# A change to a kernel

A Trainium2 kernel in Tile. Each change is traced through the code before it is run; then its result is given, and at the end why.

## The kernel

This version passes the check below.

~~~python
from contextlib import ExitStack
import concourse.bass as bass
import concourse.tile as tile
from concourse import bass_utils, mybir
from concourse.masks import make_identity
from concourse._compat import with_exitstack
F32 = mybir.dt.float32
I32 = mybir.dt.int32
F32R = mybir.dt.float32r
BF = mybir.dt.bfloat16
AF = mybir.ActivationFunctionType
ALU = mybir.AluOpType
AX = mybir.AxisListType
PSUM = bass.MemoryType.PSUM
DRAM = bass.MemoryType.DRAM
NEG = -1.0e30
EPS = 1.0e-5
def weave(*lists):
    order = []
    for li, steps in enumerate(lists):
        n = len(steps)
        for i, s in enumerate(steps):
            order.append(((i + 0.5) / n, li, i, s))
    order.sort(key=lambda t: t[:3])
    for _, _, _, s in order:
        s()
@with_exitstack
def kernel_body(
    ctx: ExitStack,
    tc: tile.TileContext,
    x: bass.AP,
    w_dkv: bass.AP,
    w_uk: bass.AP,
    w_uv: bass.AP,
    w_uq: bass.AP,
    w_o: bass.AP,
    wqkv: bass.AP,
    q_scale: bass.AP,
    k_scale: bass.AP,
    wo: bass.AP,
    ln_g: bass.AP,
    ln_b: bass.AP,
    w1: bass.AP,
    b1: bass.AP,
    w2: bass.AP,
    b2: bass.AP,
    c: bass.AP,
    wmod: bass.AP,
    rope: bass.AP,
    out: bass.AP,
):
    nc = tc.nc
    B, T, D = x.shape
    assert T == 512 and D == 128
    DEPTH = wqkv.shape[0]
    NL = w_dkv.shape[1]
    NH, HD = 16, 8
    LH, LD = 8, 64
    INNER = LH * LD
    HID = w2.shape[1]
    NB = T // 128
    ASC = 1.0 / (HD ** 0.5)
    QKS = 8.0
    const = ctx.enter_context(tc.tile_pool(name="const", bufs=1))
    ps = ctx.enter_context(tc.tile_pool(name="ps", bufs=1, space=PSUM))
    dram = ctx.enter_context(tc.tile_pool(name="dram", bufs=1, space=DRAM))
    def pst(tag, bufs):
        return ps.tile([128, 512], F32, tag=tag, bufs=bufs, name=f"ps_{tag}")
    def ps_s():
        return pst("s", 3)
    def ps_e():
        return pst("e", 3)
    def ps_m():
        return pst("m", 2)
    EXP_SET = "natural_log_exp_and_others"
    nc.scalar.preload_act_table_set(EXP_SET)
    def rsqrt_steps(pool, v, shape, tag, eng):
        y = pool.tile(shape, F32, tag=tag + "y", bufs=2, name=tag + "y")
        t = pool.tile(shape, F32, tag=tag + "t", bufs=2, name=tag + "t")
        def s0():
            nc.scalar.activation(t, v, AF.Ln)
            nc.scalar.activation(y, t, AF.Exp, scale=-0.5)
        def s1():
            eng.tensor_tensor(t, y, y, ALU.mult)
        def s2():
            eng.scalar_tensor_tensor(t, t, -0.5, v, ALU.mult, ALU.mult)
        def s3():
            eng.scalar_tensor_tensor(y, t, 1.5, y, ALU.add, ALU.mult)
        return y, [s0, s1, s2, s3]
    ident = const.tile([128, 128], F32, name="ident")
    make_identity(nc, ident)
    identb = const.tile([128, 128], BF, name="identb")
    nc.vector.tensor_copy(identb, ident)
    maskd = const.tile([128, 128], BF, name="maskd")
    nc.gpsimd.memset(maskd, 0.0)
    nc.gpsimd.affine_select(
        maskd, maskd, pattern=[[-1, 128]], compare_op=ALU.is_ge, fill=NEG, base=0, channel_multiplier=1
    )
    masks = []
    for first in (False, True):
        m = const.tile([128, 4, 128], BF, name=f"maskl{int(first)}")
        nc.gpsimd.memset(m, 0.0)
        for half in range(2):
            mh = m[64 * half : 64 * half + 64]
            nc.gpsimd.affine_select(
                mh, mh, pattern=[[0, 4], [1, 128]], compare_op=ALU.is_ge, fill=NEG, base=0, channel_multiplier=-1
            )
            nc.gpsimd.affine_select(
                mh, mh, pattern=[[0, 4], [-1, 128]], compare_op=ALU.is_ge, fill=NEG, base=64, channel_multiplier=1
            )
        if first:
            nc.gpsimd.memset(m[0:64, :, 0:64], NEG)
        masks.append(m)
    ys = const.tile([128, B, T + 1], F32, name="ys")
    nc.vector.memset(ys[64:128, :, 0:1], 0.0)
    mod = const.tile([128, 5, B], F32, name="mod")
    x1d = dram.tile([B * NB, 128, D], F32, name="x1d")
    with tc.tile_pool(name="at", bufs=1) as at:
        wqp = at.tile([128, D], F32, name="wqp")
        wkp = at.tile([128, D], F32, name="wkp")
        wvp = at.tile([128, D], F32, name="wvp")
        wog = at.tile([128, B, D], F32, name="wog")
        with tc.tile_pool(name="prep", bufs=1) as pp:
            c_sb = pp.tile([B, D], F32, name="c_sb")
            nc.sync.dma_start(out=c_sb, in_=c)
            wm = pp.tile([128, 6 * D], F32, name="wm")
            nc.scalar.dma_start(out=wm, in_=wmod)
            wd = pp.tile([128, NL], F32, name="wd")
            nc.sync.dma_start(out=wd, in_=w_dkv)
            wuk = pp.tile([NL, D], F32, name="wuk")
            nc.sync.dma_start(out=wuk, in_=w_uk)
            wuv = pp.tile([NL, D], F32, name="wuv")
            nc.sync.dma_start(out=wuv, in_=w_uv)
            wuq = pp.tile([128, D], F32, name="wuq")
            nc.sync.dma_start(out=wuq, in_=w_uq)
            wo_sb = pp.tile([128, D], F32, name="wo_sb")
            nc.scalar.dma_start(out=wo_sb, in_=w_o)
            nc.vector.tensor_copy(
                wqp.rearrange("p (d h) -> p d h", h=NH), wuq.rearrange("p (h d) -> p d h", h=NH)
            )
            p = ps_m()
            nc.tensor.transpose(p[:NL, :128], wd, ident)
            wdT = pp.tile([NL, 128], F32, name="wdT")
            nc.vector.tensor_copy(wdT, p[:NL, :128])
            p = ps_m()
            nc.tensor.matmul(p[:, 0:128], lhsT=wdT, rhs=wuk, start=True, stop=True)
            nc.tensor.matmul(p[:, 128:256], lhsT=wdT, rhs=wuv, start=True, stop=True)
            nc.vector.tensor_copy(
                wkp.rearrange("p (d h) -> p d h", h=NH), p[:, 0:128].rearrange("p (h d) -> p d h", h=NH)
            )
            nc.scalar.copy(wvp, p[:, 128:256])
            e = pp.tile([B, D], F32, name="e")
            nc.scalar.activation(e, c_sb, AF.Exp, scale=-1.0)
            nc.vector.tensor_scalar(e, e, 1.0, None, ALU.add)
            nc.vector.reciprocal(e, e)
            nc.vector.tensor_tensor(e, e, c_sb, ALU.mult)
            p = ps_m()
            nc.tensor.transpose(p[:, :B], e, ident[:B, :B])
            scT = pp.tile([128, B], F32, name="scT")
            nc.vector.tensor_copy(scT, p[:, :B])
            p = ps_m()
            for j, ch in enumerate((1, 0, 4, 3, 5)):
                nc.tensor.matmul(
                    p[:, j * B : (j + 1) * B], lhsT=wm[:, ch * D : (ch + 1) * D], rhs=scT, start=True, stop=True
                )
            nc.vector.tensor_copy(mod, p[:, : 5 * B].rearrange("p (j b) -> p j b", j=5))
            for j in (0, 2):
                nc.vector.tensor_scalar(mod[:, j, :], mod[:, j, :], 1.0, None, ALU.add)
            def clamp(dst, src, tmp):
                nc.vector.tensor_scalar(tmp, src, 0.0, 2.0, ALU.is_ge, ALU.mult)
                nc.vector.scalar_tensor_tensor(dst, src, -1.0, src, ALU.mult, ALU.max)
                nc.vector.tensor_scalar(dst, dst, 0.25, None, ALU.max)
                nc.vector.scalar_tensor_tensor(dst, tmp, -1.0, dst, ALU.add, ALU.mult)
            gt = pp.tile([128, B], F32, name="gt")
            gs = pp.tile([128, B], F32, name="gs")
            nc.vector.tensor_copy(gs, mod[:, 4, :])
            clamp(mod[:, 4, :], gs, gt)
            p = ps_m()
            nc.tensor.matmul(p[:B, :D], lhsT=scT, rhs=wm[:, 2 * D : 3 * D], start=True, stop=True)
            ga = pp.tile([B, D], F32, name="ga")
            g0 = pp.tile([B, D], F32, name="g0")
            g1 = pp.tile([B, D], F32, name="g1")
            nc.vector.tensor_copy(g0, p[:B, :D])
            clamp(ga, g0, g1)
            gad = dram.tile([B, D], F32, name="gad")
            nc.sync.dma_start(out=gad, in_=ga)
            nc.sync.dma_start(out=wog, in_=gad.unsqueeze(0).to_broadcast([128, B, D]))
            nc.vector.tensor_tensor(wog, wog, wo_sb.unsqueeze(1).to_broadcast([128, B, D]), ALU.mult)
        NS = 5
        R0, R1 = 96, 99
        qst, kst = [], []
        for i in range(NS):
            q_ = at.tile([R1, 4, T], BF, name=f"qst{i}")
            k_ = at.tile([R1, 4, T], BF, name=f"kst{i}")
            nc.vector.memset(q_, 0.0)
            nc.vector.memset(k_[0:R0], 0.0)
            nc.gpsimd.memset(k_[R0:R1], 1.0)
            qst.append(q_)
            kst.append(k_)
        vau = []
        for i in range(2):
            v_ = at.tile([128, NB, NH * 9 + 24], F32, name=f"vau{i}")
            nc.gpsimd.memset(v_, 1.0)
            vau.append(v_)
        st = {}
        def load_x(b):
            t = at.tile([128, NB, D], F32, tag="xt", bufs=5, name="xt")
            nc.sync.dma_start(out=t, in_=x[b].rearrange("(n p) d -> p n d", p=128))
            st[b] = {"x": t}
        def lnorm(src, dst, eng=None):
            s6 = at.tile([128, NB, 6], F32, tag="s6", bufs=2, name="s6")
            mv = at.tile([128, NB, 2], F32, tag="mv", bufs=2, name="mv")
            ve = at.tile([128, NB], F32, tag="ve", bufs=2, name="ve")
            for n in range(NB):
                nc.vector.bn_stats(s6[:, n, :], src[:, n, :])
            for n in range(NB):
                nc.vector.bn_aggr(mv[:, n, :], s6[:, n, :])
            nc.vector.tensor_scalar(ve, mv[:, :, 1], EPS, None, ALU.add)
            rs, nwt = rsqrt_steps(at, ve, [128, NB], "rs", nc.vector)
            for f in nwt:
                f()
            for n in range(NB):
                nc.vector.tensor_scalar(
                    dst[:, n, :], src[:, n, :], mv[:, n, 0:1], rs[:, n : n + 1], ALU.subtract, ALU.mult
                )
        def stage_a(b):
            s = st[b]
            def a1():
                s["xn"] = at.tile([128, NB, D], F32, tag="xn", bufs=2, name="xn")
                lnorm(s["x"], s["xn"])
            def a2():
                p = ps_m()
                for n in range(NB):
                    nc.tensor.transpose(p[:, n * 128 : (n + 1) * 128], s["xn"][:, n, :], ident)
                h = at.tile([128, T], F32, tag="hT", bufs=2, name="hT")
                nc.scalar.activation(h, p, AF.Identity, scale=mod[:, 0, b : b + 1], bias=mod[:, 1, b : b + 1])
                s["h"] = h
            def proj(w, key):
                def f():
                    p = ps_m()
                    nc.tensor.matmul(p, lhsT=w, rhs=s["h"], start=True, stop=True)
                    sp = at.tile([128, 3, T], BF, tag=key, bufs=2, name=key)
                    r = at.tile([128, T], F32, tag="spl", bufs=3, name="spl")
                    nc.scalar.copy(sp[:, 0, :], p)
                    nc.vector.tensor_tensor(r, p, sp[:, 0, :], ALU.subtract)
                    nc.scalar.copy(sp[:, 1, :], r)
                    nc.gpsimd.tensor_tensor(sp[:, 2, :], r, sp[:, 1, :], ALU.subtract)
                    d = dram.tile([3, HD, NH, T], BF, tag=key + "d", bufs=3, name=key + "d")
                    nc.sync.dma_start(out=d.rearrange("s d h t -> (d h) s t"), in_=sp)
                    s[key] = d
                return f
            def vproj():
                p = ps_m()
                for n in range(NB):
                    nc.tensor.matmul(
                        p[:, n * 128 : (n + 1) * 128],
                        lhsT=s["h"][:, n * 128 : (n + 1) * 128],
                        rhs=wvp,
                        start=True,
                        stop=True,
                    )
                va = vau[b % 2][:, :, : NH * 9].rearrange("p n (h e) -> p n h e", e=9)
                for n in range(NB):
                    nc.scalar.copy(
                        va[:, n, :, 0:HD], p[:, n * 128 : (n + 1) * 128].rearrange("p (h d) -> p h d", d=HD)
                    )
            return [a1, a2, proj(wqp, "qd"), proj(wkp, "kd"), vproj]
        def load_stack(u):
            b, g = divmod(u, 4)
            qs, ks = qst[u % NS], kst[u % NS]
            qd, kd = st[b]["qd"], st[b]["kd"]
            hs = slice(4 * g, 4 * g + 4)
            for row, qi, ki in ((0, 0, 0), (8, 0, 1), (16, 1, 0), (24, 1, 1), (32, 0, 2), (40, 2, 0)):
                nc.sync.dma_start(out=qs[row : row + 8], in_=qd[qi, :, hs, :])
                nc.sync.dma_start(out=ks[row : row + 8], in_=kd[ki, :, hs, :])
        def stage_b(u):
            b, g = divmod(u, 4)
            s = st[b]
            qs, ks = qst[u % NS], kst[u % NS]
            steps = []
            def start():
                s["mx", g] = at.tile([128, NB, 4], F32, tag="mx", bufs=2, name="mx")
            steps.append(start)
            def mm(p, off, hl, qb):
                n = 128 * (qb + 1)
                nc.tensor.matmul(
                    p[:, off : off + n],
                    lhsT=qs[:R0, hl, qb * 128 : (qb + 1) * 128],
                    rhs=ks[:R0, hl, 0:n],
                    start=True,
                    stop=False,
                    skip_group_check=True,
                )
                nc.tensor.matmul(
                    p[:, off + n - 128 : off + n], lhsT=identb, rhs=maskd, start=False, stop=True, skip_group_check=True
                )
            def pair(h0):
                def f():
                    mx = s["mx", g]
                    for hl in (h0, h0 + 1):
                        p = ps_s()
                        mm(p, 0, hl, 3)
                        nc.vector.tensor_reduce(mx[:, 3, hl : hl + 1], p, AX.X, ALU.max)
                        p = ps_s()
                        mm(p, 0, hl, 2)
                        mm(p, 384, hl, 0)
                        nc.vector.tensor_reduce(mx[:, 2, hl : hl + 1], p[:, 0:384], AX.X, ALU.max)
                        nc.vector.tensor_reduce(mx[:, 0, hl : hl + 1], p[:, 384:512], AX.X, ALU.max)
                    p = ps_s()
                    mm(p, 0, h0, 1)
                    mm(p, 256, h0 + 1, 1)
                    nc.vector.tensor_reduce(
                        mx[:, 1, h0 : h0 + 2], p.rearrange("p (h k) -> p h k", h=2), AX.X, ALU.max
                    )
                return f
            steps += [pair(0), pair(2)]
            def fin():
                mx = s["mx", g]
                nm = at.tile([128, NB, 3, 4], BF, tag="nm", bufs=2, name="nm")
                r = at.tile([128, NB, 4], F32, tag="nmr", bufs=2, name="nmr")
                nc.vector.tensor_scalar(nm[:, :, 0, :], mx, -1.0, None, ALU.mult)
                nc.vector.scalar_tensor_tensor(r, mx, -1.0, nm[:, :, 0, :], ALU.mult, ALU.subtract)
                nc.vector.tensor_copy(nm[:, :, 1, :], r)
                nc.vector.tensor_tensor(nm[:, :, 2, :], r, nm[:, :, 1, :], ALU.subtract)
                p = ps_m()
                for n in range(NB):
                    nc.tensor.matmul(
                        p[:12, n * 128 : (n + 1) * 128],
                        lhsT=nm[:, n].rearrange("p s h -> p (s h)"),
                        rhs=identb,
                        start=True,
                        stop=True,
                    )
                nt = at.tile([12, T], BF, tag="nt", bufs=2, name="nt")
                nc.scalar.copy(nt, p[:12, :])
                d = dram.tile([3, 4, T], BF, tag="ntd", bufs=2, name="ntd")
                nc.sync.dma_start(out=d.rearrange("s h t -> (s h) t"), in_=nt)
                nc.sync.dma_start(out=qs[R0:R1], in_=d)
            steps.append(fin)
            return steps
        SEG = {0: (0, 512), 1: (512, 384), 3: (896, 128), 2: (1024, 256)}
        def stage_c(u):
            b, g = divmod(u, 4)
            s = st[b]
            qs, ks = qst[u % NS], kst[u % NS]
            va = vau[b % 2]
            pts = {}
            steps = []
            def head(hl):
                def f():
                    pt = at.tile([128, 1280], F32, tag="pt", bufs=8, name="pt")
                    pts[hl] = pt
                    def mm(p, off, kb):
                        nc.tensor.matmul(
                            p[:, off : off + T - 128 * kb],
                            lhsT=ks[:R1, hl, kb * 128 : (kb + 1) * 128],
                            rhs=qs[:R1, hl, kb * 128 : T],
                            start=True,
                            stop=True,
                            skip_group_check=True,
                        )
                    p = ps_e()
                    mm(p, 0, 0)
                    nc.scalar.activation(pt[:, 0:512], p, AF.Exp, scale=ASC)
                    p = ps_e()
                    mm(p, 0, 1)
                    mm(p, 384, 3)
                    nc.scalar.activation(pt[:, 512:1024], p, AF.Exp, scale=ASC)
                    p = ps_e()
                    mm(p, 0, 2)
                    nc.scalar.activation(pt[:, 1024:1280], p[:, :256], AF.Exp, scale=ASC)
                    for o, step in ((0, 512), (896, 128)):
                        v = pt[:, o : o + 2 * step].rearrange("p (s k) -> p s k", s=2)[:, :, 0:128]
                        nc.gpsimd.affine_select(
                            v, v, pattern=[[0, 2], [1, 128]], compare_op=ALU.is_ge, fill=0.0, base=0,
                            channel_multiplier=-1,
                        )
                return f
            def av():
                p = ps_m()
                for kb in range(NB):
                    off, n = SEG[kb]
                    for hl in range(4):
                        h = 4 * g + hl
                        nc.tensor.matmul(
                            p[32 * hl : 32 * hl + 32, kb * 128 : T],
                            lhsT=va[:, kb, h * 9 : h * 9 + 32],
                            rhs=pts[hl][:, off : off + n],
                            start=(kb == 0),
                            stop=(kb == NB - 1),
                            skip_group_check=True,
                        )
                if g == 0:
                    s["o"] = at.tile([128, 4, T], F32, tag="o", bufs=2, name="o")
                nc.scalar.copy(s["o"][:, g, :], p)
            return [head(0), head(1), head(2), head(3)], av
        def stage_d(b):
            s = st[b]
            def d1(n):
                def f():
                    p = ps_m()
                    for g in range(4):
                        nc.tensor.transpose(
                            p[:, g * 128 : (g + 1) * 128], s["o"][:, g, n * 128 : (n + 1) * 128], ident
                        )
                    pv = p.rearrange("p (h e) -> p h e", e=32)
                    rd = at.tile([128, NH], F32, tag="rd", bufs=2, name="rd")
                    nc.vector.reciprocal(rd, pv[:, :, HD])
                    if n == 0:
                        s["ctx"] = at.tile([128, NB, D], F32, tag="ctx", bufs=2, name="ctx")
                    nc.vector.tensor_tensor(
                        s["ctx"][:, n, :].rearrange("p (h d) -> p h d", d=HD),
                        pv[:, :, 0:HD],
                        rd.unsqueeze(2).to_broadcast([128, NH, HD]),
                        ALU.mult,
                    )
                return f
            def d2():
                p = ps_m()
                for n in range(NB):
                    nc.tensor.transpose(p[:, n * 128 : (n + 1) * 128], s["ctx"][:, n, :], ident)
                cT = at.tile([128, T], F32, tag="cT", bufs=2, name="cT")
                nc.scalar.copy(cT, p)
                s["cT"] = cT
            def d3():
                p = ps_m()
                for n in range(NB):
                    nc.tensor.matmul(
                        p[:, n * 128 : (n + 1) * 128],
                        lhsT=s["cT"][:, n * 128 : (n + 1) * 128],
                        rhs=wog[:, b, :],
                        start=True,
                        stop=True,
                    )
                xf = s["x"].rearrange("p n d -> p (n d)")
                nc.vector.tensor_tensor(xf, p, xf, ALU.add)
                nc.sync.dma_start(out=x1d[b * NB : (b + 1) * NB].rearrange("n p d -> p n d"), in_=s["x"])
                s["xn2"] = at.tile([128, NB, D], F32, tag="xn", bufs=2, name="xn2")
                lnorm(s["x"], s["xn2"])
            def d4():
                p = ps_m()
                for n in range(NB):
                    nc.tensor.transpose(p[:, n * 128 : (n + 1) * 128], s["xn2"][:, n, :], ident)
                nc.scalar.activation(
                    ys[0:64, b, 0:T], p[0:64], AF.Identity, scale=mod[0:64, 2, b : b + 1], bias=mod[0:64, 3, b : b + 1]
                )
                nc.scalar.activation(
                    ys[64:128, b, 1 : T + 1],
                    p[64:128],
                    AF.Identity,
                    scale=mod[64:128, 2, b : b + 1],
                    bias=mod[64:128, 3, b : b + 1],
                )
                del st[b]
            return [d1(0), d1(1), d1(2), d1(3), d2, d3, d4]
        NU = 4 * B
        load_x(0)
        load_x(1) if B > 1 else None
        for f in stage_a(0):
            f()
        load_stack(0)
        load_stack(1)
        load_stack(2)
        load_stack(3)
        a_steps = {}
        d_steps = {}
        prev_av = None
        for u in range(-2, NU + 5):
            lists = []
            if 0 <= u < NU:
                heads, av = stage_c(u)
                lists.append(heads)
            b_next = u + 2
            if b_next < NU:
                lists.append(stage_b(b_next))
            extra = []
            if prev_av is not None:
                extra.append(prev_av)
                prev_av = None
            if 0 <= u < NU:
                prev_av = av
            if (u + 6) % 4 == 0 and 0 < (u + 6) // 4 < B:
                a_steps[(u + 6) // 4] = stage_a((u + 6) // 4)
            for ba, steps in list(a_steps.items()):
                k = u + 6 - 4 * ba
                extra += steps[2 * k : 2 * k + 2] if k < 2 else steps[4:]
                if k >= 2:
                    del a_steps[ba]
            if u >= 4 and u % 4 == 1:
                d_steps[u // 4 - 1] = stage_d(u // 4 - 1)
            for bd, steps in list(d_steps.items()):
                k = u - 4 * bd - 5
                extra += steps[2 * k : 2 * k + 2] if k < 3 else steps[6:]
                if k >= 3:
                    del d_steps[bd]
            if extra:
                lists.append(extra)
            weave(*lists)
            ul = u + 4
            if 4 <= ul < NU:
                load_stack(ul)
            if (u + 2) % 4 == 0 and (u + 2) // 4 + 2 < B:
                load_x((u + 2) // 4 + 2)
    wts = ctx.enter_context(tc.tile_pool(name="wts", bufs=1))
    rp = wts.tile([128, NB, 4, LD], F32, name="rp")
    nc.scalar.dma_start(out=rp, in_=rope.rearrange("n p j d -> p n j d"))
    HC = [(o, min(128, HID - o)) for o in range(0, HID, 128)]
    def split(src, shape, name, bufs=1, pool=wts, rows=None):
        hi = pool.tile(shape, F32R, tag=name + "h", bufs=bufs, name=name + "h")
        lo = pool.tile(shape, F32R, tag=name + "l", bufs=bufs, name=name + "l")
        s = src if rows is None else src[:rows]
        h = hi if rows is None else hi[:rows]
        l = lo if rows is None else lo[:rows]
        nc.scalar.copy(h, s)
        nc.gpsimd.tensor_tensor(l, s, h.bitcast(F32), ALU.subtract)
        return hi, lo
    def mm3(p, wh, wl, mh, ml, start, stop):
        nc.tensor.matmul(p, lhsT=wh, rhs=mh, start=start, stop=False)
        nc.tensor.matmul(p, lhsT=wh, rhs=ml, start=False, stop=False)
        nc.tensor.matmul(p, lhsT=wl, rhs=mh, start=False, stop=stop)
    for l in range(DEPTH):
        last = l == DEPTH - 1
        W = {}
        with tc.tile_pool(name=f"stage{l}", bufs=1) as sp:
            t = sp.tile([128, 3 * INNER], F32, name="wq_s")
            nc.scalar.dma_start(out=t, in_=wqkv[l])
            W["qkv"] = split(t, [128, 3 * INNER], "wq")
            t = sp.tile([128, 4, D], F32, name="wo_s")
            nc.scalar.dma_start(out=t, in_=wo[l].rearrange("(c p) d -> p c d", p=128))
            W["o"] = split(t, [128, 4, D], "wo")
            lg = wts.tile([128, 2], F32, tag="lg", name="lg")
            nc.scalar.dma_start(out=lg[:, 0:1], in_=ln_g[l].unsqueeze(1))
            nc.scalar.dma_start(out=lg[:, 1:2], in_=ln_b[l].unsqueeze(1))
            bb = wts.tile([128, 7], F32, tag="bb", name="bb")
            nc.vector.memset(bb, 0.0)
            nc.scalar.dma_start(out=bb[:, 6:7], in_=b2[l].unsqueeze(1))
            for j in range(2):
                for i, (o, n) in enumerate(HC):
                    nc.scalar.dma_start(
                        out=bb[:n, 3 * j + i : 3 * j + i + 1], in_=b1[l, j * HID + o : j * HID + o + n].unsqueeze(1)
                    )
            t = sp.tile([128, 6, 128], F32, name="w1_s")
            nc.vector.memset(t, 0.0)
            for j in range(2):
                for i, (o, n) in enumerate(HC):
                    nc.scalar.dma_start(out=t[:, 3 * j + i, :n], in_=w1[l, :, j * HID + o : j * HID + o + n])
            p = ps_m()
            for i in range(6):
                nc.tensor.matmul(p[:, i : i + 1], lhsT=t[:, i, :], rhs=lg[:, 1:2], start=True, stop=True)
            nc.vector.tensor_tensor(bb[:, 0:6], bb[:, 0:6], p[:, 0:6], ALU.add)
            nc.vector.tensor_scalar(t, t, lg[:, 0:1], None, ALU.mult)
            W["1"] = split(t, [128, 6, 128], "w1")
            t = sp.tile([128, 3, D], F32, name="w2_s")
            nc.vector.memset(t, 0.0)
            for i, (o, n) in enumerate(HC):
                nc.scalar.dma_start(out=t[:n, i, :], in_=w2[l, o : o + n, :])
            W["2"] = split(t, [128, 3, D], "w2")
            qk = sp.tile([128, 2, LD], F32, name="qk_s")
            nc.scalar.dma_start(out=qk[:, 0, :], in_=q_scale[l].unsqueeze(0).to_broadcast([128, LD]))
            nc.scalar.dma_start(out=qk[:, 1, :], in_=k_scale[l].unsqueeze(0).to_broadcast([128, LD]))
            tab = wts.tile([128, NB, 4, LD], F32, tag="tab", name="tab")
            for j in range(4):
                nc.vector.tensor_tensor(
                    tab[:, :, j, :],
                    rp[:, :, j, :],
                    qk[:, j // 2, :].unsqueeze(1).to_broadcast([128, NB, LD]),
                    ALU.mult,
                )
        wqh, wql = W["qkv"]
        woh, wol = W["o"]
        with tc.tile_pool(name=f"la{l}", bufs=1) as la:
            nc.scalar.preload_act_table_set(EXP_SET)
            v2 = []
            for i in range(2):
                v_ = la.tile([128, NB, INNER], F32, name=f"v2_{i}")
                nc.gpsimd.memset(v_[0:64, 0, :], 0.0)
                v2.append(v_)
            st = {}
            def proj_steps(b):
                s = st[b] = {}
                y = ys[:, b, 0:T]
                def p0():
                    hh = la.tile([128, T], F32R, tag="hh", bufs=2, name="hh")
                    hl = la.tile([128, T], F32R, tag="hl", bufs=2, name="hl")
                    nc.scalar.copy(hh, y)
                    nc.gpsimd.tensor_tensor(hl, y, hh.bitcast(F32), ALU.subtract)
                    s["h"] = hh, hl
                    s["q"] = la.tile([128, 4, T], F32, tag="qT", bufs=2, name="qT")
                    s["k"] = la.tile([128, 4, T], F32, tag="kT", bufs=2, name="kT")
                    s["v1"] = la.tile([128, NB, INNER], F32, tag="v1", bufs=2, name="v1")
                    s["rq"] = la.tile([128, NB, LH], F32, tag="rq", bufs=2, name="rq")
                def blk(n):
                    cols = slice(n * 128, (n + 1) * 128)
                    loc = {}
                    def mm():
                        hh, hl = s["h"]
                        for j in range(3):
                            p = loc[j] = ps_s()
                            wc = slice(j * INNER, (j + 1) * INNER)
                            nc.tensor.matmul(p, lhsT=hh[:, cols], rhs=wqh[:, wc], start=True, stop=False)
                            nc.tensor.matmul(p, lhsT=hh[:, cols], rhs=wql[:, wc], start=False, stop=False)
                            nc.tensor.matmul(p, lhsT=hl[:, cols], rhs=wqh[:, wc], start=False, stop=True)
                        ss = la.tile([128, 2, LH], F32, tag="ss", bufs=2, name="ss")
                        for j in range(2):
                            p = loc[j]
                            pv = p.rearrange("p (h d) -> p h d", d=LD)
                            sq = la.tile([128, LH, LD], F32, tag="sq", bufs=2, name="sq")
                            nc.scalar.activation(sq, pv, AF.Square)
                            t1 = la.tile([128, LH, LD], F32, tag="t1", bufs=3, name="t1")
                            t2 = la.tile([128, LH, LD], F32, tag="t2", bufs=3, name="t2")
                            for k, t in enumerate((t1, t2)):
                                nc.vector.tensor_tensor(
                                    t,
                                    pv,
                                    tab[:, n, 2 * j + k, :].unsqueeze(1).to_broadcast([128, LH, LD]),
                                    ALU.mult,
                                )
                            nc.vector.tensor_reduce(ss[:, j, :], sq, AX.X, ALU.add)
                            r = la.tile([128, LH, LD], F32, tag="r", bufs=3, name="r")
                            nc.gpsimd.tensor_tensor(r[:, :, 0:32], t1[:, :, 0:32], t2[:, :, 32:64], ALU.add)
                            nc.gpsimd.tensor_tensor(r[:, :, 32:64], t1[:, :, 32:64], t2[:, :, 0:32], ALU.add)
                            loc["r", j] = r
                        nc.scalar.copy(s["v1"][:, n, :], loc[2])
                        nc.vector.tensor_scalar(ss, ss, 1.0e-24, None, ALU.max)
                        rk, nwt = rsqrt_steps(la, ss, [128, 2, LH], "rk", nc.vector)
                        for f in nwt:
                            f()
                        nc.vector.tensor_scalar(s["rq"][:, n, :], rk[:, 0, :], QKS, None, ALU.mult)
                        kr = loc["r", 1]
                        nc.gpsimd.tensor_tensor(
                            kr, kr, rk[:, 1, :].unsqueeze(2).to_broadcast([128, LH, LD]), ALU.mult
                        )
                    def tr():
                        for j, key in ((0, "q"), (1, "k")):
                            p = ps_m()
                            r = loc["r", j].rearrange("p h d -> p (h d)")
                            for hp in range(4):
                                nc.tensor.transpose(
                                    p[:, hp * 128 : (hp + 1) * 128], r[:, hp * 128 : (hp + 1) * 128], ident
                                )
                            nc.scalar.copy(s[key][:, :, cols], p.rearrange("p (c t) -> p c t", c=4))
                    return mm, tr
                blks = [blk(n) for n in range(NB)]
                def shift_v():
                    nc.sync.dma_start(out=v2[b % 2][64:128], in_=s["v1"][0:64])
                    nc.sync.dma_start(out=v2[b % 2][0:64, 1:NB], in_=s["v1"][64:128, 0 : NB - 1])
                steps = [p0, blks[0][0]]
                for n in range(1, NB):
                    steps += [blks[n][0], blks[n - 1][1]]
                steps += [shift_v, blks[NB - 1][1]]
                return steps
            def chunk_stages(b, cc):
                s = st[b]
                loc = {}
                q0 = 128 * cc
                def s1():
                    pp = [ps_e(), ps_e()]
                    for p in pp:
                        nc.tensor.matmul(
                            p,
                            lhsT=identb,
                            rhs=masks[int(cc == 0)].rearrange("p a k -> p (a k)"),
                            start=True,
                            stop=False,
                            skip_group_check=True,
                        )
                    for hp in range(4):
                        for par in range(2):
                            r0 = 64 * par
                            for w in range(2):
                                k0 = q0 + 64 * w - 64
                                lo = 64 if k0 < 0 else 0
                                nc.tensor.matmul(
                                    pp[par][64 * w : 64 * w + 64, hp * 128 + lo : hp * 128 + 128],
                                    lhsT=s["q"][r0 : r0 + 64, hp, q0 + 64 * w : q0 + 64 * w + 64],
                                    rhs=s["k"][r0 : r0 + 64, hp, k0 + lo : k0 + 128],
                                    start=False,
                                    stop=True,
                                    skip_group_check=True,
                                )
                    rqv = s["rq"][:, cc, :].rearrange("p (c two) -> p two c", two=2)
                    for par in range(2):
                        p = pp[par]
                        m = la.tile([128, 4], F32, tag="m", bufs=6, name="m")
                        nb = la.tile([128, 4], F32, tag="nb", bufs=6, name="nb")
                        den = la.tile([128, 4], F32, tag="den", bufs=6, name="den")
                        pr = la.tile([128, 4, 128], F32, tag="pr", bufs=6, name="pr")
                        rq = rqv[:, par, :]
                        nc.vector.tensor_reduce(m, p.rearrange("p (h k) -> p h k", h=4), AX.X, ALU.max)
                        nc.vector.scalar_tensor_tensor(nb, m, -1.0, rq, ALU.mult, ALU.mult)
                        for hp in range(4):
                            nc.scalar.activation(
                                pr[:, hp, :],
                                p[:, hp * 128 : (hp + 1) * 128],
                                AF.Exp,
                                scale=rq[:, hp : hp + 1],
                                bias=nb[:, hp : hp + 1],
                                accum_out=den[:, hp : hp + 1],
                            )
                        nc.vector.reciprocal(den, den)
                        nc.gpsimd.tensor_tensor(pr, pr, den.unsqueeze(2).to_broadcast([128, 4, 128]), ALU.mult)
                        loc["pr", par] = pr
                def s2():
                    for par in range(2):
                        p = ps_m()
                        for hp in range(4):
                            nc.tensor.transpose(p[:, hp * 128 : (hp + 1) * 128], loc["pr", par][:, hp, :], ident)
                        pT = la.tile([128, 4, 128], F32, tag="pT", bufs=4, name="pT")
                        nc.scalar.copy(pT.rearrange("p h q -> p (h q)"), p)
                        loc["pT", par] = pT
                def s3():
                    if cc == 0:
                        s["oh"] = la.tile([128, 4, T], F32R, tag="oh", bufs=1, name="oh")
                        s["ol"] = la.tile([128, 4, T], F32R, tag="ol", bufs=1, name="ol")
                    p = ps_m()
                    for hp in range(4):
                        for w in range(2):
                            v = v2[b % 2] if w == 0 else s["v1"]
                            for par in range(2):
                                h = 2 * hp + par
                                nc.tensor.matmul(
                                    p[64 * par : 64 * par + 64, hp * 128 + 64 * w : hp * 128 + 64 * w + 64],
                                    lhsT=v[:, cc, h * LD : (h + 1) * LD],
                                    rhs=loc["pT", par][:, hp, 64 * w : 64 * w + 64],
                                    start=True,
                                    stop=True,
                                    skip_group_check=True,
                                )
                    pv = p.rearrange("p (c t) -> p c t", c=4)
                    oh = s["oh"][:, :, q0 : q0 + 128]
                    nc.scalar.copy(oh, pv)
                    nc.vector.tensor_tensor(s["ol"][:, :, q0 : q0 + 128], pv, oh.bitcast(F32), ALU.subtract)
                return s1, s2, s3
            def out_step(b):
                s = st[b]
                def f():
                    p = ps_m()
                    for hp in range(4):
                        mm3(p, woh[:, hp, :], wol[:, hp, :], s["oh"][:, hp, :], s["ol"][:, hp, :], hp == 0, hp == 3)
                    for r0, o in ((0, 0), (64, 1)):
                        v = ys[r0 : r0 + 64, b, o : o + T]
                        nc.vector.tensor_tensor(v, p[r0 : r0 + 64], v, ALU.add)
                    del st[b]
                return f
            for f in proj_steps(0):
                f()
            seq = [(b, cc) for b in range(B) for cc in range(NB)]
            chunks = {}
            nxt = []
            for i in range(len(seq) + 2):
                steps = []
                if i < len(seq):
                    b, cc = seq[i]
                    if cc == 0:
                        nxt = proj_steps(b + 1) if b + 1 < B else []
                    chunks[i] = chunk_stages(b, cc)
                    steps.append(chunks[i][0])
                if 0 <= i - 1 < len(seq):
                    steps.append(chunks[i - 1][1])
                if 0 <= i - 2 < len(seq):
                    b2_, cc2 = seq[i - 2]
                    steps.append(chunks.pop(i - 2)[2])
                    if cc2 == NB - 1:
                        steps.append(out_step(b2_))
                k = len(nxt) if i % NB == NB - 1 else min(len(nxt), 3)
                more, nxt = nxt[:k], nxt[k:]
                weave(*[x for x in (steps, more) if x])
        w1h, w1l = W["1"]
        w2h, w2l = W["2"]
        with tc.tile_pool(name=f"ml{l}", bufs=1) as ml:
            st = {}
            def mlp_steps(b):
                s = st[b] = {}
                def f1():
                    if last:
                        t = ml.tile([128, NB, D], F32, tag="x1", bufs=3, name="x1")
                        nc.sync.dma_start(out=t, in_=x1d[b * NB : (b + 1) * NB].rearrange("n p d -> p n d"))
                        s["x1"] = t
                    p = ps_e()
                    for n in range(NB):
                        nc.tensor.transpose(p[:, n * 128 : (n + 1) * 128], ys[:, b, n * 128 : (n + 1) * 128], ident)
                    s6 = ml.tile([128, NB, 6], F32, tag="s6", bufs=2, name="s6")
                    mv = ml.tile([128, NB, 2], F32, tag="mv", bufs=2, name="mv")
                    rs = ml.tile([128, NB], F32, tag="rs", bufs=2, name="rs")
                    z = ml.tile([128, NB, D], F32, tag="z", bufs=2, name="z")
                    for n in range(NB):
                        nc.vector.bn_stats(s6[:, n, :], p[:, n * 128 : (n + 1) * 128])
                    for n in range(NB):
                        nc.vector.bn_aggr(mv[:, n, :], s6[:, n, :])
                    ve = ml.tile([128, NB], F32, tag="ve", bufs=2, name="ve")
                    nt = ml.tile([128, NB], F32, tag="nt", bufs=2, name="nt")
                    nc.vector.tensor_scalar(ve, mv[:, :, 1], EPS, None, ALU.add)
                    nc.vector.tensor_scalar(nt.bitcast(I32), ve.bitcast(I32), 1, None, ALU.logical_shift_right)
                    nc.vector.tensor_scalar(
                        rs.bitcast(I32), nt.bitcast(I32), -1, 0x5F3759DF, ALU.mult, ALU.add
                    )
                    for _ in range(3):
                        nc.gpsimd.tensor_tensor(nt, rs, rs, ALU.mult)
                        nc.gpsimd.tensor_tensor(nt, nt, ve, ALU.mult)
                        nc.gpsimd.tensor_scalar(nt, nt, -0.5, 1.5, ALU.mult, ALU.add)
                        nc.gpsimd.tensor_tensor(rs, rs, nt, ALU.mult)
                    for n in range(NB):
                        nc.vector.tensor_scalar(
                            z[:, n, :],
                            p[:, n * 128 : (n + 1) * 128],
                            mv[:, n, 0:1],
                            rs[:, n : n + 1],
                            ALU.subtract,
                            ALU.mult,
                        )
                    s["z"] = z
                def f2():
                    p = ps_e()
                    for n in range(NB):
                        nc.tensor.transpose(p[:, n * 128 : (n + 1) * 128], s["z"][:, n, :], ident)
                    zh = ml.tile([128, T], F32R, tag="zh", bufs=2, name="zh")
                    zl = ml.tile([128, T], F32R, tag="zl", bufs=2, name="zl")
                    nc.scalar.copy(zh, p)
                    nc.vector.tensor_tensor(zl, p, zh.bitcast(F32), ALU.subtract)
                    s["zT"] = zh, zl
                def f3(i):
                    def f():
                        zh, zl = s["zT"]
                        n = HC[i][1]
                        pa, pg = ps_s(), ps_s()
                        mm3(pg, w1h[:, 3 + i, :], w1l[:, 3 + i, :], zh, zl, True, True)
                        mm3(pa, w1h[:, i, :], w1l[:, i, :], zh, zl, True, True)
                        g = ml.tile([128, T], F32, tag="g", bufs=2, name="g")
                        nc.scalar.activation(g, pg, AF.Gelu, bias=bb[:, 3 + i : 4 + i])
                        u = ml.tile([128, T], F32, tag="u", bufs=2, name="u")
                        nc.vector.scalar_tensor_tensor(u, pa, bb[:, i : i + 1], g, ALU.add, ALU.mult)
                        uh = ml.tile([128, T], F32R, tag="uh", bufs=4, name="uh")
                        ul = ml.tile([128, T], F32R, tag="ul", bufs=4, name="ul")
                        nc.scalar.copy(uh, u)
                        nc.gpsimd.tensor_tensor(ul, u, uh.bitcast(F32), ALU.subtract)
                        s["u", i] = uh, ul
                    return f
                def f4():
                    p = ps_m()
                    for i in range(3):
                        uh, ul = s["u", i]
                        mm3(p, w2h[:, i, :], w2l[:, i, :], uh, ul, i == 0, i == 2)
                    for r0, o in ((0, 0), (64, 1)):
                        v = ys[r0 : r0 + 64, b, o : o + T]
                        nc.vector.scalar_tensor_tensor(
                            v, p[r0 : r0 + 64], bb[r0 : r0 + 64, 6:7], v, ALU.add, ALU.add
                        )
                def f5():
                    gy = ml.tile([128, T], F32, tag="gy", bufs=2, name="gy")
                    for r0, o in ((0, 0), (64, 1)):
                        nc.scalar.activation(
                            gy[r0 : r0 + 64],
                            ys[r0 : r0 + 64, b, o : o + T],
                            AF.Copy,
                            scale=mod[r0 : r0 + 64, 4, b : b + 1],
                        )
                    p = ps_m()
                    for n in range(NB):
                        nc.tensor.transpose(p[:, n * 128 : (n + 1) * 128], gy[:, n * 128 : (n + 1) * 128], ident)
                    ot = ml.tile([128, NB, D], F32, tag="ot", bufs=2, name="ot")
                    nc.vector.tensor_tensor(
                        ot.rearrange("p n d -> p (n d)"), p, s["x1"].rearrange("p n d -> p (n d)"), ALU.add
                    )
                    nc.sync.dma_start(out=out[b].rearrange("(n p) d -> p n d", p=128), in_=ot)
                return [f1], [f2, f3(0), f3(1), f3(2)], [f4] + ([f5] if last else [])
            allsteps = [mlp_steps(b) for b in range(B)]
            for i in range(-1, B + 1):
                lists = []
                if 0 <= i < B:
                    lists.append(allsteps[i][1])
                if i + 1 < B:
                    lists.append(allsteps[i + 1][0])
                if 0 <= i - 1 < B:
                    lists.append(allsteps[i - 1][2])
                weave(*lists)
_INS = [
    "L0_attn_x", "L0_attn_W_DKV", "L0_attn_W_UK", "L0_attn_W_UV", "L0_attn_W_UQ", "L0_attn_W_O",
    "L0_ffn_wqkv", "L0_ffn_q_scale", "L0_ffn_k_scale", "L0_ffn_wo", "L0_ffn_ln_g", "L0_ffn_ln_b",
    "L0_ffn_w1", "L0_ffn_b1", "L0_ffn_w2", "L0_ffn_b2", "L0_c", "L0_wmod",
]
def rope_table():
    import numpy as np
    f = np.float32
    half = np.arange(0, 64, 2).astype(f)
    inv = (f(1.0) / np.power(f(10000.0), half / f(64.0))).astype(f)
    t = np.arange(512).astype(f)
    fr = (t[:, None] * inv[None, :]).astype(f)
    base = ((half + f(25.6)) / f(89.6)).astype(f)
    power = ((t - f(256.0)) / f(32.0)).astype(f)
    sc = np.power(base[None, :], power[:, None]).astype(f)
    cos, sin = np.cos(fr), np.sin(fr)
    rows = []
    for s in (sc, f(1.0) / sc):
        rows.append(np.concatenate([cos * s, cos * s], axis=1))
        rows.append(np.concatenate([sin * s, -(sin * s)], axis=1))
    tab = np.stack(rows, axis=1).astype(f)
    return np.ascontiguousarray(tab.reshape(4, 128, 4, 64))
def kernel(**inputs):
    import numpy as _np
    import concourse.bacc as _bacc
    import concourse.tile as _tile
    from concourse import mybir as _mybir
    from concourse.bass_utils import run_bass_kernel_spmd as _run
    nc = _bacc.Bacc("TRN2", target_bir_lowering=False, num_devices=1)
    arrays, args = {}, []
    feed = [(n, inputs[n]) for n in _INS] + [("rope", rope_table())]
    for name, a in feed:
        a = _np.ascontiguousarray(a)
        arrays[f"in_{name}_dram"] = a
        args.append(nc.dram_tensor(f"in_{name}_dram", a.shape, _mybir.dt.from_np(a.dtype), kind="ExternalInput").ap())
    shape = inputs["L0_attn_x"].shape
    args.append(nc.dram_tensor("out_0_dram", tuple(shape), _mybir.dt.float32, kind="ExternalOutput").ap())
    with _tile.TileContext(nc) as tc:
        kernel_body(tc, *args)
    r = _run(nc, [arrays], core_ids=[0])
    return r.results[0]["out_0_dram"]
~~~

## The check

Each version is built for the chip and then run in the instruction-level simulator with its race detector on. The run must end, and the outputs must be finite and agree with the reference within bounds. A version can fail by a data race, a semaphore race, a deadlock, NaN or inf, wrong values, a read of memory that it has not written, or a refusal by the build. The simulator fills memory that was never written with NaN and refuses most reads of bytes that still belong to an earlier tile. Tile gives a tile its slot at its first write; tiles of one tag take their slots in the order in which the code first writes them, while other ready work may be reordered; a deadlock over slots is found when the kernel is built. The race detector takes semaphore waits and drains, with what follows from them, as order. Queue order serves between TensorE's matmuls and transposes, except in the row-tile case below; on another engine it does not order a compute instruction's write after an earlier compute instruction's read, whatever the distance. It also counts as data races, when nothing orders them, two engines on one PSUM bank and 32-partition quadrant, reads included; two matmuls from different row tiles of one tiling mode into one bank and quadrant; and two Pool instructions in which different Q7 cores both read or both write the same 16 partitions, the cores being counted from each operand's start partition. A wait on an engine's compute instruction covers its earlier compute instructions. Most reads of SBUF or PSUM bytes last written under another tensor's name are refused, padding included.

## Change 1, to the kernel above

~~~diff
--- before.py
+++ after.py
@@ -911,6 +911,7 @@
     shape = inputs["L0_attn_x"].shape
     args.append(nc.dram_tensor("out_0_dram", tuple(shape), _mybir.dt.float32, kind="ExternalOutput").ap())
     with _tile.TileContext(nc) as tc:
-        kernel_body(tc, *args)
+        with tc.manual_schedule():
+            kernel_body(tc, *args)
     r = _run(nc, [arrays], core_ids=[0])
     return r.results[0]["out_0_dram"]
~~~

### Trace

1. The diff has one hunk. `kernel_body(tc, *args)` now runs under `with tc.manual_schedule():`. No operand, shape, pool tag, buffer count, bank or semaphore is edited. What can change is the order in which all traced instructions are emitted. The body of `manual_schedule` is not printed. Its name and placement say that the order as written replaces the scheduler's reordering, and the steps below rest on that reading.

2. Data dependencies run from earlier code to later code, so written order cannot close a cycle through them. Slots differ: a tile's first write needs a free slot, and the release depends on every accessor of the old tile. Question: does any tag first write tile number bufs+1 before the code has reached the last reader of the oldest tile? Previously other ready work could pass such a write.

3. Attention part, tag `pt`, bufs=8. Trip u writes four in the heads. `av(u)` is first in `extra` at trip u+1, where four more are written. Eight are live at most, and trip u+2 begins after `av(u)`. This closes at bufs=8.

4. Tag `xt`, bufs=5: x(b) is last read in d3 at u=4b+7, while x(b+5) is loaded at u=4b+10. Tag `xn`, bufs=2: a1 and a2 run in one trip, and xn2 lives from d3 to d4, so two are live at most. Tag `o`, bufs=2: written from u=4b+1, read until 4b+6, and o(b+2) comes at 4b+9. Tags `mx` and `nm` are used up within one `stage_b`. The DRAM tag `qdd`, bufs=3, is read by the last `load_stack` of b−3 long before b writes it. All fit in written order.

5. PSUM tags: `s` takes three tiles in `blk.mm`, and all three are read inside the same `mm`. `e` takes two in s1, read there. `m` is consumed within each step. No PSUM tile outlives its step.

6. Layer part, tag `r`, bufs=3. Each `mm` writes two: `r = la.tile(..., tag="r", bufs=3, ...)` for j=0 and 1. The order is `steps = [p0, blks[0][0]]`, then `steps += [blks[n][0], blks[n - 1][1]]`: p0, mm0, mm1, tr0, mm2, tr1. mm0 fills slots 0 and 1, mm1 with j=0 fills slot 2, and mm1 with j=1 needs a fourth. The oldest, mm0's q tile, is last read by `nc.tensor.transpose(... r[:, ...], ident)` in tr0, after mm1. In a single written list, the first Pool add into the fourth tile stands before the reader that must release its slot. This already happens in `for f in proj_steps(0): f()`, for any B.

7. Does that close if only each engine's queue is kept in order? Pool would wait there, while TensorE could go on through mm1's matmuls to tr0 and release the slot. So step 6 is a cycle for a single emission order, but not necessarily one between queues. A second place settles more.

8. Tag `v1`, bufs=2. v1(0) and v1(1) hold both slots. At i=4, cc==0 with b=1 sets `nxt = proj_steps(2)` when B is at least 3, and three of its steps are woven in: s1(4), p0, s2(3), mm0, s3(2), mm1. mm0 has `nc.scalar.copy(s["v1"][:, n, :], loc[2])`, the first write of v1(2). It needs v1(0), whose last reader is s3 of chunk (0,3), run at i=5 through `v = v2[b % 2] if w == 0 else s["v1"]`. ScalarE stops at that copy.

9. TensorE then reaches mm1 of the same proj. Its third `ps_s()` needs the slot of mm0's `loc[2]`, which the stopped copy has yet to read. TensorE stops before s3 of chunk (0,3), whose matmuls release v1(0). The copy waits on TensorE and TensorE on the copy. The Trainium skill's PSUM page says matmuls start and complete in program order, so s3 cannot overtake. This is a cycle even with independent queues. B is not printed; `xt` with five buffers suggests more than two batches.

10. Remaining places: `pT`, bufs=4, has two written by s2 and two read by s3 per trip, so it fits. `oh`, bufs=1, is read by `out_step` before the next batch's s3 with cc=0. In the MLP part, `uh`, bufs=4, has three tiles per batch: those of i−1 are read in f4, woven with f3 of i. f4 sits at 1/2 (or 1/4 when last), before f3(1) at 5/8, so it fits.

11. Ranking: the `r` tag meets the cycle first, at the first projection of layer 0, and the `v1` tag is a stronger cycle later. Both are waits over slots that the scheduler's reordering had been resolving, and such a deadlock is found at build. One doubt is what the unseen method does. The forecast is a deadlock.

Verdict before the run: it deadlocks (chance of passing: 8 in 100).

### Result

The version deadlocked.

~~~text
DeadlockException: Deadlock detected!
Tile v1_13246 (needed by I-13295, InstTensorCopy from kernel.py::623) is waiting for a slot of tag 'v1' (without tag= or offset=, a tile's tag is its name) of pool 'la0' (bufs=2); all of that tag's slots are held by v1_12476, v1_12710.
Tile ps_s_13333 (needed by I-13334, InstMatmult from kernel.py::600) is waiting for a slot of tag 's' of pool 'ps' (bufs=3); all of that tag's slots are held by ps_s_13270, ps_s_13325, ps_s_13329.
If the tiles on a line above must be live at the same time, raise bufs= for their tag or give some of them another tag.
  line 913, in kernel: with _tile.TileContext(nc) as tc:
~~~

## Trying a fix

Steps 8 and 9 found this. v1_13246 is v1(2), waiting while v1_12476 and v1_12710, batches 0 and 1, hold both slots. ps_s_13333 is mm1's third tile; ps_s_13270 is mm0's loc[2]. The repair must put mm0 after the last s3 of two batches earlier.

~~~diff
--- before.py
+++ after.py
@@ -752,5 +752,5 @@
                 if i < len(seq):
                     b, cc = seq[i]
-                    if cc == 0:
+                    if cc == 2:
                         nxt = proj_steps(b + 1) if b + 1 < B else []
                     chunks[i] = chunk_stages(b, cc)
~~~

Chunk (0,3) ends at i=5; batch 2's mm0 now comes at i=6, so v1(0) is released before its slot is wanted. Trip 6 takes three steps and trip 7 the other seven, before s1 of batch 2. The r waits remain, but each tr directly follows the mm that needs it. No buffer is added. The MLP slots fit in written order; the risk is a later fault that this deadlock hid. Chance of passing: 87 in 100.

The patched version passed the check.

The pass confirms that starting at cc==2 clears the `v1` and `s` cycle and that no second fault was hidden; the patched version was not run on a chip. The patch cures the fault, keeps `manual_schedule`, and gives up the overlap of projections with each batch's first two chunks. "The repair must put mm0" later is too strong: in slots alone, `bufs=3` for `v1` would also do, space permitting, untested.

## Why change 1 failed

The rule, a settled one that the message bears out, is that a tile's first write waits for a slot, and a reader written later frees it only if that reader's engine can still reach it, or if reordering lets it pass. Before the change, the same `v1` and `s` lines were protected by that reordering: ready s3 matmuls could pass the stalled ones of mm1.

On a chip. The build stops while the instructions are being ordered, so no program exists and nothing reaches a chip.

The trace in hindsight. Steps 8 and 9 decided it and match the message. Step 11 ranked the wrong cause first: "The `r` tag meets the cycle first, at the first projection of layer 0" is false. The message names only `v1` and `s`, and the patched version passes with `r` still at bufs=3 and still in written order, so, as step 7 allowed, TensorE runs on to tr0 and frees the fourth tile's slot. Step 1's reading of `manual_schedule`, whose body is not printed, was a guess. The runs bear it out as order per engine. The message settles that B is at least 3, which step 8 left open: it names three `v1` tiles, and each batch makes one.

To carry over. When a change fixes instructions in written order, check for each tag whether tile bufs+1 is first written before the last reader of the oldest tile, and then whether that reader's own engine can still reach it. If it cannot, and no other slot of the tag can come free, the waits close a cycle and the build deadlocks; here the cycle ran across two engines and through a second tag, `s`.
